# A change to a kernel

A Trainium2 kernel in raw Bass. Each change is traced through the code before it is run; then its result is given, and at the end why.

## The inputs

The reference program's inputs, by name, type and shape:

~~~text
L0_attn_hidden_states: float32 [4, 256, 512]
L0_attn_Wq: float32 [4096, 512]
L0_attn_bq: float32 [4096]
L0_attn_Wk: float32 [1024, 512]
L0_attn_bk: float32 [1024]
L0_attn_Wv: float32 [1024, 512]
L0_attn_bv: float32 [1024]
L0_attn_Wo: float32 [512, 4096]
L0_attn_M: float32 [8, 128, 128]
L0_attn_z: float32 [8, 128]
L0_ffn_W_base: float32 [512, 512]
L0_ffn_b_base: float32 [512]
L0_ffn_W_router: float32 [8, 512]
L0_ffn_A: float32 [8, 16, 512]
L0_ffn_B: float32 [8, 512, 16]
L1_attn_in_proj_w: float32 [18560, 512]
L1_attn_conv_w: float32 [10240, 1, 4]
L1_attn_conv_b: float32 [10240]
L1_attn_dt_bias: float32 [128]
L1_attn_A_log: float32 [128]
L1_attn_D: float32 [128]
L1_attn_norm_w: float32 [8192]
L1_attn_out_proj_w: float32 [512, 8192]
L1_ffn_W_up: float32 [512, 512]
L1_ffn_gate_w: float32 [4, 512]
L1_ffn_expert_bias: float32 [4]
L1_ffn_lora_A: float32 [4, 8, 512]
L1_ffn_lora_B: float32 [4, 512, 8]
~~~

## The kernel

This version passes the check below. Parts that the changes do not touch are left out, as marked.

~~~python
import concourse.bass as bass
import numpy as np
from concourse import mybir
from contextlib import ExitStack
F32 = mybir.dt.float32
F32R = mybir.dt.float32r
ALU = mybir.AluOpType
ACT = mybir.ActivationFunctionType
AX = mybir.AxisListType
P = 128
TOKENS, DIM = 1024, 512
NT = TOKENS // P
KT = DIM // P
HALF = 512
SEQS, CHUNKS = 4, 2
# ... lines 16 to 18 left out
SH, SP_, SG = 128, 64, 8
GH = SH // SG
UH = GH // 2
CT = UH * SP_ // P
INTER = SH * SP_
CONV_TILES = 2 + 2 * CT
PROJ_TILES = 2 + 4 * CT
TAPS = 4
# ... lines 27 to 30 left out
def f(ap):
    return ap.bitcast(F32)
def taken(nc, sems, name):
    sems.append(nc.alloc_semaphore(name))
    return sems[-1]
def give_back(nc, sems):
    nc.clear_and_free_semaphores(list(sems))
    nc.all_engine_barrier()
    sems.clear()
def mixer_kernel(nc, x_in, wq, bq, wo, mt, z, ffn0, ffn1, w_in, w_dt, par, dt_bias, a_log, w_out, out):
    sems = []
    with ExitStack() as ctx:
# ... lines 43 to 55 stand in the diff
            x = inner.enter_context(nc.sbuf_tensor("x", [P, NT, DIM], F32))
            n, ssm_norm = (Norm(nc, inner, sems, tag, x, ident, bank) for tag in ("e0n", "pn"))
            with ExitStack() as weights:
                w = ExpertWeights(nc, weights, sems, "e0", *ffn0, experts=8, rank=16)
# ... lines 60 to 70 stand in the diff
        n = Norm(nc, ctx, sems, "e1n", x, ident, bank)
        combine_block(nc, sems, x, x_saved, acc, ssum, w, n)
        experts_block(nc, sems, "e1", x, xh, xl, ident, bank, w, n, experts=4, rank=8, top2=False, scaling=1.0,
                      split_low=True, out=out)
class Norm:
    def __init__(self, nc, ctx, sems, tag, x, ident, bank):
        self.x, self.ident, self.bank = x, ident, bank
        def sb(name, shape, dt=F32):
            return ctx.enter_context(nc.sbuf_tensor(f"{tag}_{name}", shape, dt))
        def sem(name):
            return taken(nc, sems, (f"{tag}_{name}"))
# ... lines 82 to 94 left out
def rsqrt_vector(nc, dve, link, small, sd_ready, waits=1):
# ... lines 96 to 101 left out
def norm_vector(nc, dve, n, xh, xl, loaded=None):
    count = [0]
    def link(ins):
        count[0] += 1
        ins.then_inc(n.chain, 1)
        dve.wait_ge(n.chain, count[0])
# ... lines 108 to 113 left out
        last = nc.vector.bn_aggr(n.mv[:, t, :], n.stats[:, t, :])
# ... lines 115 to 117 left out
    link(nc.vector.scalar_tensor_tensor(out=n.small[:, 4, :], in0=n.mv[:, :, 0], scalar=-1.0,
                                        in1=n.small[:, 5, :], op0=ALU.mult, op1=ALU.mult))
# ... lines 120 to 126 left out
    for t in range(NT):
# ... lines 128 to 130 left out
        cols = slice(t * P, (t + 1) * P)
        nc.vector.tensor_tensor(xl[:, :, cols], n.bank[:, t % 2, :].rearrange("p (k c) -> p k c", k=KT),
                                f(xh[:, :, cols]), ALU.subtract).then_inc(n.lo_ready, 1)
def norm_scalar(nc, act, n, xh, between=None, after=None):
# ... lines 135 to 144 left out
def norm_tensor(nc, pe, n, after=None):
# ... lines 146 to 159 left out
def attention_block(nc, sems, x, xh, xl, ident, bank, x_in, wq, bq, wo, mt, z, next_weights, next_norm):
    with ExitStack() as ctx:
        def sb(name, shape, dt=F32):
            return ctx.enter_context(nc.sbuf_tensor("a_" + name, shape, dt))
        def sem(name):
            return taken(nc, sems, ("a_" + name))
# ... lines 166 to 172 left out
        mt_sb = sb("mt", [P, AH, P])
# ... lines 174 to 207 left out
        with nc.Block() as block:
# ... lines 209 to 227 left out
            def _(pool):
                nc.gpsimd.memset(ident[:], 1.0).then_inc(zeroed, 1)
                pool.wait_ge(zeroed, 1)
                nc.gpsimd.affine_select(out=ident[:], in_=ident[:], compare_op=ALU.is_equal, fill=0.0, base=0,
                                        pattern=[[-1, P]], channel_multiplier=1).then_inc(ident_ready, 1)
# ... lines 233 to 293 left out
                def link(ins):
                    count[0] += 1
                    ins.then_inc(chain, 1)
                    dve.wait_ge(chain, count[0])
# ... lines 298 to 376 left out
class ExpertWeights:
# ... lines 378 to 380 left out
        def sb(name, shape, dt=F32):
            return ctx.enter_context(nc.sbuf_tensor(f"{tag}_{name}", shape, dt))
        self.base = [sb("wb_raw", [P, KT, DIM]), sb("wb_h", [P, KT, DIM], F32R), sb("wb_l", [P, KT, DIM], F32R)]
        self.a = [sb("wa_raw", [P, KT, AW]), sb("wa_h", [P, KT, AW], F32R), sb("wa_l", [P, KT, AW], F32R)]
        self.b = [sb("b_raw", [self.ER, DIM]), sb("b_h", [self.ER, DIM], F32R), sb("b_l", [self.ER, DIM], F32R)]
        self.bias = sb("bias", [P, bias.shape[-1]])
# ... lines 387 to 392 left out
    def load(self, sp):
        w_base, w_a, w_router, w_b, bias = self.sources
# ... lines 395 to 409 left out
def experts_block(nc, sems, tag, x, xh, xl, ident, bank, w, n, *, experts, rank, top2, scaling, split_low=False,
# ... lines 411 to 413 left out
    with ExitStack() as ctx:
        def sb(name, shape, dt=F32):
            return ctx.enter_context(nc.sbuf_tensor(f"{tag}_{name}", shape, dt))
        def sem(name):
            return taken(nc, sems, (f"{tag}_{name}"))
# ... lines 419 to 437 left out
        stored = sem("stored")
        chain = sem("chain")
        with nc.Block() as block:
# ... lines 441 to 477 left out
                def link(ins):
                    count[0] += 1
                    ins.then_inc(chain, 1)
                    dve.wait_ge(chain, count[0])
# ... lines 482 to 538 left out
            def _(pe):
                def base(t):
# ... lines 541 to 569 left out
                for t in range(NT):
                    hf, cols = t // (NT // 2), slice(t % (NT // 2) * P, (t % (NT // 2) + 1) * P)
                    pe.wait_ge(hwt_ready, hf + 1)
                    three_pass(nc, bank[:, 4 + t % 4, :], hwt_h[:, hf, cols], hwt_l[:, hf, cols],
                               b_h[:], b_l[:], False, True).then_inc(out_done, 1)
                    if 4 <= t + 3 < NT:
                        base(t + 3)
def project_half(nc, bank, w_h, w_l, xh, xl, j, hf):
    cols = slice(hf * HALF, (hf + 1) * HALF)
    for k in range(KT):
# ... lines 580 to 586 stand in the diff
        def sb(name, shape, dt=F32):
            return ctx.enter_context(nc.sbuf_tensor("p_" + name, shape, dt))
        def sem(name):
            return taken(nc, sems, ("p_" + name))
        w_raw = sb("w_raw", [P, KT, SH])
        w_h = sb("w_h", [P, KT, SH], F32R)
        w_l = sb("w_l", [P, KT, SH], F32R)
        bias = sb("bias", [P, 1])
# ... lines 595 to 597 left out
        e = sb("e", [P, TOKENS])
        r = sb("r", [P, TOKENS])
        w2 = sb("w2", [P, TOKENS])
        q = sb("q", [P, TOKENS])
        dt = sb("dt", [P, TOKENS])
# ... lines 603 to 614 stand in the diff
        w_ready = sem("w_ready")
        a_ready = sem("a_ready")
        dt_mm = sem("dt_mm")
        positive_ready = sem("positive_ready")
# ... lines 619 to 625 stand in the diff
        tiles_hi = sem("tiles_hi")
# ... lines 627 to 629 left out
        with nc.Block() as block:
            @block.sync
            def _(sp):
                sp.dma_start(w_raw[:], w_dt).then_inc(w_loaded, 16)
                sp.dma_start(bias[:], dt_bias).then_inc(w_loaded, 16)
                sp.dma_start(alog[:], a_log).then_inc(w_loaded, 16)
                for j in range(2):
# ... lines 637 to 648 stand in the diff
                pool.wait_ge(tiles_hi, 1)
                nc.gpsimd.tensor_tensor(tile_l[:], tile_raw[:, 0:2, :, :], f(tile_h[:]),
                                        ALU.subtract).then_inc(tiles_split, 1)
            @block.scalar
            def _(act):
                norm_scalar(nc, act, n, xh)
                act.wait_ge(tiles_loaded, 32)
                nc.scalar.activation(tile_h[:], tile_raw[:, 0:2, :, :], ACT.Copy).then_inc(tiles_hi, 1)
                act.wait_ge(w_loaded, 48)
                nc.scalar.activation(a_pos[:], alog[:], ACT.Exp).then_inc(a_ready, 1)
# ... lines 659 to 671 left out
            def _(dve):
                count = [0]
                def link(ins):
                    count[0] += 1
                    ins.then_inc(chain, 1)
                    dve.wait_ge(chain, count[0])
# ... lines 678 to 693 left out
                link(nc.vector.scalar_tensor_tensor(out=dt[:], in0=q[:], scalar=2.0, in1=positive[:],
                                                    op0=ALU.mult, op1=ALU.add))
                dve.wait_ge(a_ready, 1)
                link(nc.vector.tensor_scalar(adt[:], dt[:], a_pos[:, 0:1], None, ALU.mult))
                dve.wait_ge(consts, 1)
                for t in range(NT):
# ... lines 700 to 713 stand in the diff
            @block.tensor
            def _(pe):
# ... lines 716 to 718 left out
                for hf in range(2):
                    cols = slice(hf * HALF, (hf + 1) * HALF)
                    for k in range(KT):
                        last = three_pass(nc, bank[:, 2 + hf, :], w_h[:, k, :], w_l[:, k, :], xh[:, k, cols],
                                          xl[:, k, cols], k == 0, k == KT - 1)
                last.then_inc(dt_mm, 1)
                pe.wait_ge(tiles_split, 1)
                for hf in range(2):
# ... lines 727 to 738 stand in the diff
            return ctx.enter_context(nc.sbuf_tensor("m_" + name, shape, dt))
        def sem(name):
            return taken(nc, sems, ("m_" + name))
        CW = UH * P
        XW = UH * SP_
# ... lines 744 to 751 stand in the diff
        c_cm = sb("c_cm", [P, TOKENS])
        xc = sb("xc", [P, CT, TOKENS])
# ... lines 754 to 768 stand in the diff
        sq_acc = sb("sq_acc", [P, NT, P])
# ... lines 770 to 775 left out
        wo_l = sb("wo_l", [P, CT, DIM], F32R)
# ... lines 777 to 783 stand in the diff
        w_split = sem("w_split")
        wo_loaded = [sem(f"wo_loaded{i}") for i in range(WO_BUFS)]
        wo_split = sem("wo_split")
        half_done = sem("half_done")
        gate_end = sem("gate_end")
        proj_done = sem("proj_done")
        first_tap = sem("first_tap")
# ... lines 791 to 806 stand in the diff
        xdt_ready = sem("xdt_ready")
# ... lines 808 to 810 left out
        y_ready = sem("y_ready")
        sq_ready = sem("sq_ready")
        sq_summed = sem("sq_summed")
        units_ready = sem("units_ready")
# ... lines 815 to 821 left out
        acc_added = sem("acc_added")
        dve_chain = sem("dve_chain")
        C_PER, G_PER = CONV_TILES, 2 * CT
        def tiles(half):
            found = [("conv", i) for i in range(2)] if half == 0 else []
            found += [("conv", 2 + half * CT + i) for i in range(CT)] + [("gate", half * CT + i) for i in range(CT)]
            base = 0 if half == 0 else 2 + 2 * CT
            return [(base + i, kind, i_kind) for i, (kind, i_kind) in enumerate(found)]
        def nth(g, half, t, back=0):
            return g * (2 * NT) + (max(half * NT + t + 1 - back, 0) + START)
        def tile_nth(g, j, back=0):
# ... lines 833 to 839 stand in the diff
            return n, n + 1
        def both(pair):
            return bank[:, pair:pair + 2, :].rearrange("p a c -> p (a c)")
        with nc.Block() as block:
            @block.sync
            def _(sp):
# ... lines 846 to 857 left out
                def group(g, last_group):
                    for half in range(2):
                        for i, (j, _, _) in enumerate(tiles(half)):
                            load = j + W_BUFS
                            if load < PROJ_TILES or not last_group:
                                sp.wait_ge(w_split, g * PROJ_TILES + load + 1)
                                src = (w_in[g, load] if load < PROJ_TILES else w_in[g + 1, load - PROJ_TILES])
                                sp.dma_start(w_raw[:, j % W_BUFS, :, :], src).then_inc(w_loaded[j % W_BUFS], 16)
                            ct = i - len(tiles(half)) + CT + 2
                            if 0 <= ct < CT:
                                k = half * CT + ct
                                sp.wait_ge(wo_split, g * 2 * CT + k + 1)
                                sp.dma_start(wo_raw[:, k % WO_BUFS, :], w_out[g, k]).then_inc(wo_loaded[k % WO_BUFS], 16)
                with sp.Fori(0, SG - 1) as g:
                    group(g, False)
                group(SG - 1, True)
# ... lines 874 to 891 stand in the diff
                                            f(w_h[:, j % 2, :, :]), ALU.subtract).then_inc(w_split, 1)
                def group(g, last_group):
                    for half in range(2):
                        for j, _, _ in tiles(half)[2:]:
                            w_low(g, j)
                        for t in range(NT):
# ... lines 898 to 900 left out
                            for i in ([0] if t == 0 else []) + ([t + 1] if t + 1 < NT else []):
                                if i % CHUNKS == 0:
                                    pool.wait_ge(xdt_ready, nth(g, half, i))
# ... lines 904 to 928 left out
                group(SG - 1, True)
# ... lines 930 to 938 stand in the diff
                                         ACT.Copy).then_inc(w_hi, 1)
# ... lines 940 to 946 stand in the diff
                            nc.scalar.activation(conv[:, c % 2, :], both(2 * (j % 2)), ACT.Identity,
                                                 bias=par_g[:, w + TAPS:w + TAPS + 1],
                                                 scale=par_g[:, w + TAPS - 1:w + TAPS]).then_inc(first_tap, 1)
                        def silu(c):
# ... lines 951 to 975 stand in the diff
                                tap(j, c)
                            else:
                                nc.scalar.activation(gate[:, c % CT, :], both(2 * (j % 2)),
                                                     ACT.Silu).then_inc(gate_done, 1)
                            if i + 2 < len(todo):
                                w_high(g, todo[i + 2][0])
# ... lines 982 to 1012 stand in the diff
                            t = i - 1
                            if t % CHUNKS == 0:
                                act.wait_ge(b_stage, nth(g, half, t))
                                nc.scalar.activation(state[:], bank[:, 6, :], ACT.Copy).then_inc(state_ready, 1)
# ... lines 1017 to 1029 stand in the diff
                                nc.scalar.activation(gate[:, c % CT, HALF:], bank[:, 2 * (j % 2) + 1, :],
                                                     ACT.Silu).then_inc(gate_end, 1)
# ... lines 1032 to 1035 left out
            def _(dve):
                def load_par(g):
                    nc.vector.tensor_copy(par_g[:], par_all[:, bass.ds(g, 1), :].rearrange("p a b -> p (a b)")
# ... lines 1039 to 1051 stand in the diff
                        chain[0] += 1
                        ins.then_inc(dve_chain, 1)
                        dve.wait_ge(dve_chain, g * DVE_CHAIN + chain[0])
                    dve.wait_ge(par_ready, g + 1)
# ... lines 1056 to 1061 stand in the diff
                            if kind != "conv":
                                continue
                            dve.wait_ge(first_tap, g * C_PER + c + 1)
                            src = bank[:, 2 * (j % 2):2 * (j % 2) + 2, :].rearrange("p a (b l) -> p (a b) l", b=2)
                            dst = conv[:, c % 2, :].rearrange("p (b l) -> p b l", b=SEQS)
# ... lines 1067 to 1075 left out
                        if half == 0:
                            dve.wait_ge(cb_done, g + 1)
                            nc.vector.tensor_tensor(cb[:], bank[:, 4:6, :].rearrange("p a (b c) -> p (a b) c", c=P),
                                                    causal[:].unsqueeze(1).to_broadcast([P, NT, P]),
                                                    ALU.mult).then_inc(cb_ready, 1)
                            dve.wait_ge(cb_ready, g + 1)
                        dve.wait_ge(out_done, nth(g, half, -1))
                        for ct in range(CT):
# ... lines 1084 to 1087 left out
                            link(nc.vector.tensor_scalar(raw, raw, par_g[:, nw:nw + 1], None, ALU.mult))
                            link(nc.vector.tensor_copy(wo_h[:, ct, :], raw))
                            nc.vector.tensor_tensor(wo_l[:, ct, :], raw, f(wo_h[:, ct, :]),
# ... lines 1091 to 1100 stand in the diff
                                last = nc.vector.scalar_tensor_tensor(
                                    out=y[:, t % 2, ct, :], in0=xc[:, ct, t * P:(t + 1) * P],
                                    scalar=par_g[:, d:d + 1], in1=rest[:, ct, :], op0=ALU.mult, op1=ALU.add)
                            return last
                        for i in range(NT + 2):
# ... lines 1106 to 1111 stand in the diff
                                    y[:, t % 2, :, :],
                                    bank[:, 6 if t == 1 else 3, :].rearrange("p (c l) -> p c l", c=CT),
                                    e_all[:, :, b * P:(b + 1) * P], ALU.mult))
                                link(add_dx(t, y[:, t % 2, :, :]))
                            if i < NT:
                                dve.wait_ge(x_turned, nth(g, half, i))
                                dve.wait_ge(b_stage, nth(g, half, i, 2))
# ... lines 1119 to 1123 left out
                            if 1 <= i <= NT:
                                t = i - 1
                                cols = slice(t * P, (t + 1) * P)
# ... lines 1127 to 1162 left out
            def _(pe):
                def project(g, j, halves=2):
                    pe.wait_ge(w_split, g * PROJ_TILES + j + 1 + W_BUFS)
                    project_half(nc, bank, w_h, w_l, xh, xl, j, 0).then_inc(half_done, 1)
                    if halves == 2:
                        project_half(nc, bank, w_h, w_l, xh, xl, j, 1).then_inc(proj_done, 1)
# ... lines 1169 to 1182 stand in the diff
                                last = nc.tensor.transpose(bank[:, 7 if i < 2 else 2, ct * P:(ct + 1) * P],
                                                           xc[:, ct, i * P:(i + 1) * P], ident[:])
                            last.then_inc(x_turned, 1)
                        for i, (j, kind, c) in enumerate(todo):
                            if i == 1:
                                pe.wait_ge(xdt_ready, nth(g, half, -1))
                                pe.wait_ge(y_ready, nth(g, half, -1))
                            elif i > 1:
                                _, kind2, c2 = todo[i - 2]
                                pe.wait_ge(*((conv_done, conv_nth(g, c2)) if kind2 == "conv" else
# ... lines 1193 to 1210 stand in the diff
                                    cols = slice(t * P, (t + 1) * P)
                                    last = nc.tensor.matmul(bank[:, 4 + t // 4, (t % 4) * P:(t % 4 + 1) * P],
# ... lines 1213 to 1229 stand in the diff
                            pe.wait_ge(state_ready, g * NT + half * (NT // 2) + t // 2 + 1)
                            pe.wait_ge(y_ready, nth(g, half, t, 2))
                            if t == 3:
                                pe.wait_ge(gate_end, g * 2 + half + 1)
                            for ct in range(CT):
                                last = nc.tensor.matmul(bank[:, 6 if t == 1 else 3, ct * P:(ct + 1) * P],
                                                        state[:, ct * P:(ct + 1) * P],
# ... lines 1237 to 1250 stand in the diff
                                pe.wait_ge(xdt_ready, nth(g, half, t))
                                pe.wait_ge(y_ready, nth(g, half, t, 2))
                                for h in range(UH):
                                    row = (h % 2) * SP_
# ... lines 1255 to 1258 left out
                                if t % CHUNKS == 0:
                                    if t == 2:
                                        pe.wait_ge(y_ready, nth(g, half, 1))
# ... lines 1262 to 1265 left out
                            if i == 1:
                                turn_x(1)
                                j = todo[-1][0]
                                project_half(nc, bank, w_h, w_l, xh, xl, j, 1).then_inc(proj_done, 1)
                            if i == 2:
                                from_state(1)
# ... lines 1272 to 1278 stand in the diff
                                pe.wait_ge(zl_ready, nth(g, half, t))
                                pe.wait_ge(acc_added, nth(g, half, t, 1))
                                if t == 0:
                                    pe.wait_ge(wo_split, g * 2 * CT + half * CT + CT + WO_BUFS)
                                for ct in range(CT):
# ... lines 1284 to 1292 left out
                for t in range(NT):
# ... lines 1294 to 1300 stand in the diff
def combine_block(nc, sems, x, x_saved, acc, ssum, next_weights, next_norm):
    with ExitStack() as ctx:
        small = ctx.enter_context(nc.sbuf_tensor("c_small", [P, 6, NT], F32))
        x_loaded = [taken(nc, sems, f"c_x_loaded{t}") for t in range(NT)]
        var_ready = taken(nc, sems, ("c_var_ready"))
        sd_ready = taken(nc, sems, ("c_sd_ready"))
        chain = taken(nc, sems, ("c_chain"))
# ... lines 1308 to 1324 left out
                def link(ins):
                    count[0] += 1
                    ins.then_inc(chain, 1)
                    dve.wait_ge(chain, count[0])
# ... lines 1329 to 1342 left out
def _layout(i):
# ... lines 1344 to 1350 left out
    w_in = np.concatenate([bs, cs, xs[:, :CT], gates[:, :CT], xs[:, CT:], gates[:, CT:]], 1)
# ... lines 1352 to 1384 left out
~~~

## The check

Each version is built for the chip and then run in the instruction-level simulator with its race detector on. The run must end, and the outputs must be finite and agree with the reference within bounds. A version can fail by a data race, a semaphore race, a deadlock, NaN or inf, wrong values, a read of memory that it has not written, or a refusal by the build. The simulator fills memory that was never written with NaN and refuses most reads of bytes that still belong to an earlier tile. The race detector takes semaphore waits and drains, with what follows from them, as order. Queue order serves between TensorE's matmuls and transposes, except in the row-tile case below; on another engine it does not order a compute instruction's write after an earlier compute instruction's read, whatever the distance. It also counts as data races, when nothing orders them, two engines on one PSUM bank and 32-partition quadrant, reads included; two matmuls from different row tiles of one tiling mode into one bank and quadrant; and two Pool instructions in which different Q7 cores both read or both write the same 16 partitions, the cores being counted from each operand's start partition. A wait on an engine's compute instruction covers its earlier compute instructions. Most reads of SBUF or PSUM bytes last written under another tensor's name are refused, padding included.

## Change 1, to the kernel above

~~~diff
--- before.py
+++ after.py
@@ -43,13 +43,14 @@
         def sb(name, shape, dt=F32):
             return ctx.enter_context(nc.sbuf_tensor(name, shape, dt))
         x_saved = nc.dram_tensor("x_saved", (P, NT, DIM), F32, kind="Internal").ap()
-        ncs_dram = nc.dram_tensor("ncs_split", (2, SH, TOKENS), F32, kind="Internal").ap()
-        ecs_dram = nc.dram_tensor("ecs_split", (2, SH, SEQS * P), F32, kind="Internal").ap()
+        ncs_dram = nc.dram_tensor("ncs_rows", (NT, SH, P), F32, kind="Internal").ap()
+        ecs_dram = nc.dram_tensor("ecs_rows", (SH, SEQS * P), F32, kind="Internal").ap()
         bank = ctx.enter_context(nc.psum_tensor("bank", [P, 8, HALF], F32))
         ident = sb("ident", [P, P])
         xh = sb("xh", [P, KT, TOKENS], F32R)
         xl = sb("xl", [P, KT, TOKENS], F32R)
         dt_tok = sb("dt_tok", [P, NT, SH])
+        ncs_tok = sb("ncs_tok", [P, NT, SH])
         to_end = sb("to_end", [P, SEQS, SH])
         w_bufs = sb("w_raw", [P, W_BUFS, KT, P]), sb("w_h", [P, 2, KT, P], F32R), sb("w_l", [P, 2, KT, P], F32R)
         with ExitStack() as inner:
@@ -60,11 +61,12 @@
                 attention_block(nc, sems, x, xh, xl, ident, bank, x_in, wq, bq, wo, mt, z, w, n)
                 experts_block(nc, sems, "e0", x, xh, xl, ident, bank, w, n, experts=8, rank=16, top2=True,
                               scaling=2.0, next_norm=ssm_norm)
-            ssm_prepare(nc, sems, x, ssm_norm, x_saved, ident, bank, xh, xl, dt_tok, to_end, w_dt, dt_bias, a_log,
+            ssm_prepare(nc, sems, x, ssm_norm, x_saved, ident, bank, xh, xl, dt_tok, ncs_tok, to_end, w_dt, dt_bias, a_log,
                         ncs_dram, ecs_dram, w_bufs, w_in)
             give_back(nc, sems)
         acc, ssum = sb("acc", [P, NT, DIM]), sb("ssum", [P, NT])
-        ssm_scan(nc, sems, ident, bank, acc, ssum, xh, xl, dt_tok, to_end, w_bufs, w_in, par, w_out, ncs_dram, ecs_dram)
+        ssm_scan(nc, sems, ident, bank, acc, ssum, xh, xl, dt_tok, ncs_tok, to_end, w_bufs, w_in, par, w_out, ncs_dram,
+                 ecs_dram)
         give_back(nc, sems)
         x = sb("x2", [P, NT, DIM])
         w = ExpertWeights(nc, ctx, sems, "e1", *ffn1, experts=4, rank=8)
@@ -580,7 +582,7 @@
         last = three_pass(nc, bank[:, 2 * (j % 2) + hf, :], w_h[:, j % 2, k, :], w_l[:, j % 2, k, :],
                           xh[:, k, cols], xl[:, k, cols], k == 0, k == KT - 1)
     return last
-def ssm_prepare(nc, sems, x, n, x_saved, ident, bank, xh, xl, dt_tok, to_end, w_dt, dt_bias, a_log, ncs_dram,
+def ssm_prepare(nc, sems, x, n, x_saved, ident, bank, xh, xl, dt_tok, ncs_tok, to_end, w_dt, dt_bias, a_log, ncs_dram,
                 ecs_dram, w_bufs, w_in):
     tile_raw, tile_h, tile_l = w_bufs
     with ExitStack() as ctx:
@@ -603,12 +605,8 @@
         adt = sb("adt", [P, TOKENS])
         ones = sb("ones", [P, P])
         ncs = sb("ncs", [P, TOKENS])
-        ncs_h = sb("ncs_h", [P, TOKENS], F32R)
-        ncs_l = sb("ncs_l", [P, TOKENS], F32R)
         neg_last = sb("neg_last", [P, SEQS])
         ecs = sb("ecs", [P, SEQS, P])
-        ecs_h = sb("ecs_h", [P, SEQS, P], F32R)
-        ecs_l = sb("ecs_l", [P, SEQS, P], F32R)
         end = sb("end", [P, SEQS, P])
         w_loaded = sem("w_loaded")
         consts = sem("consts")
@@ -619,7 +617,6 @@
         e_ready = sem("e_ready")
         ncs_ready = sem("ncs_ready")
         exps_ready = sem("exps_ready")
-        ecs_ready = sem("ecs_ready")
         turned = sem("turned")
         stored = sem("stored")
         tiles_loaded = sem("tiles_loaded")
@@ -637,12 +634,11 @@
                     sp.dma_start(tile_raw[:, j, :, :], w_in[0, j]).then_inc(tiles_loaded, 16)
                 sp.dma_start(x_saved, x[:]).then_inc(stored, 16)
                 sp.wait_ge(ncs_ready, 1)
-                sp.dma_start(ncs_dram[0], f(ncs_h[:])).then_inc(stored, 16)
-                sp.dma_start(ncs_dram[1], f(ncs_l[:])).then_inc(stored, 16)
-                sp.wait_ge(ecs_ready, 1)
-                sp.dma_start(ecs_dram[0], f(ecs_h[:]).rearrange("p a b -> p (a b)")).then_inc(stored, 16)
-                sp.dma_start(ecs_dram[1], f(ecs_l[:]).rearrange("p a b -> p (a b)")).then_inc(stored, 16)
-                sp.wait_ge(stored, 80)
+                sp.dma_start(ncs_dram.rearrange("t h s -> h t s"),
+                             ncs[:].rearrange("p (t s) -> p t s", t=NT)).then_inc(stored, 16)
+                sp.wait_ge(exps_ready, 1)
+                sp.dma_start(ecs_dram, ecs[:].rearrange("p a b -> p (a b)")).then_inc(stored, 16)
+                sp.wait_ge(stored, 48)
             @block.gpsimd
             def _(pool):
                 nc.gpsimd.memset(ones[:], 1.0).then_inc(consts, 1)
@@ -700,14 +696,11 @@
                     cols = slice(t * P, (t + 1) * P)
                     last = nc.vector.tensor_tensor_scan(ncs[:, cols], ones[:], adt[:, cols], 0.0, ALU.mult, ALU.add)
                 link(last)
-                link(nc.vector.tensor_copy(ncs_h[:], ncs[:]))
-                nc.vector.tensor_tensor(ncs_l[:], ncs[:], f(ncs_h[:]), ALU.subtract)
                 v = ncs[:].rearrange("p (b c s) -> p b c s", b=SEQS, c=CHUNKS)
                 nc.vector.tensor_scalar(neg_last[:], v[:, :, 0, P - 1], -1.0, None, ALU.mult).then_inc(ncs_ready, 1)
-                dve.wait_ge(exps_ready, 1)
-                link(nc.vector.tensor_copy(ecs_h[:], ecs[:]))
-                nc.vector.tensor_tensor(ecs_l[:], ecs[:], f(ecs_h[:]), ALU.subtract).then_inc(ecs_ready, 1)
                 dve.wait_ge(turned, 1)
+                nc.vector.tensor_copy(ncs_tok[:].rearrange("p t h -> p (t h)"),
+                                      bank[:, 2:4, :].rearrange("p a c -> p (a c)"))
                 nc.vector.tensor_copy(dt_tok[:].rearrange("p t h -> p (t h)"),
                                       bank[:, 4:6, :].rearrange("p a c -> p (a c)"))
                 nc.vector.tensor_copy(to_end[:].rearrange("p t h -> p (t h)"), bank[:, 6, :])
@@ -727,12 +720,13 @@
                     project_half(nc, bank, tile_h, tile_l, xh, xl, 0, hf)
                 pe.wait_ge(exps_ready, 1)
                 for t in range(NT):
-                    nc.tensor.transpose(bank[:, 4 + t // 4, (t % 4) * P:(t % 4 + 1) * P], dt[:, t * P:(t + 1) * P],
-                                        ident[:])
+                    cols = slice((t % 4) * P, (t % 4 + 1) * P)
+                    nc.tensor.transpose(bank[:, 4 + t // 4, cols], dt[:, t * P:(t + 1) * P], ident[:])
+                    nc.tensor.transpose(bank[:, 2 + t // 4, cols], ncs[:, t * P:(t + 1) * P], ident[:])
                 for b in range(SEQS):
                     last = nc.tensor.transpose(bank[:, 6, b * P:(b + 1) * P], end[:, b, :], ident[:])
                 last.then_inc(turned, 1)
-def ssm_scan(nc, sems, ident, bank, acc, ssum, xh, xl, dt_tok, to_end, w_bufs, w_in, par, w_out, ncs_dram,
+def ssm_scan(nc, sems, ident, bank, acc, ssum, xh, xl, dt_tok, ncs_tok, to_end, w_bufs, w_in, par, w_out, ncs_dram,
              ecs_dram):
     with ExitStack() as ctx:
         def sb(name, shape, dt=F32):
@@ -744,8 +738,6 @@
         par_all = sb("par_all", [P, SG, PAR])
         par_g = sb("par_g", [P, PAR])
         causal = sb("causal", [P, P])
-        head_cols = sb("head_cols", [2 * UH, CT, P], F32R)
-        head_f = sb("head_f", [2 * UH, UH])
         w_raw, w_h, w_l = w_bufs
         conv = sb("conv", [P, 2, TOKENS])
         b_cm = sb("b_cm", [P, TOKENS])
@@ -754,15 +746,14 @@
         gate = sb("gate", [P, CT, TOKENS])
         cb = sb("cb", [P, NT, P])
         b_tok = sb("b_tok", [P, SEQS, P])
-        own = sb("own", [2 * UH + 2, NT, P], F32R)
-        rows = sb("rows", [2 * UH + 2, 2, CW], F32R)
+        rows = sb("rows", [P, 2, CW])
         mt = sb("mt", [P, 2, UH, P])
         dt_u = sb("dt_u", [P, NT, UH])
+        ncs_u = sb("ncs_u", [P, NT, UH])
         end_u = sb("end_u", [P, SEQS, UH])
         xdt = sb("xdt", [P, 2, XW])
         xdd = sb("xdd", [P, XW])
         state = sb("state", [P, XW])
-        e_rows = sb("e_rows", [2 * UH, SEQS * P], F32R)
         e_all = sb("e_all", [P, CT, SEQS * P])
         y = sb("y", [P, 2, CT, P])
         ysq = sb("ysq", [P, CT, P])
@@ -777,7 +768,6 @@
         acc_zeroed = sem("acc_zeroed")
         par_loaded = sem("par_loaded")
         pool_built = sem("pool_built")
-        consts_ready = sem("consts_ready")
         par_ready = sem("par_ready")
         w_loaded = [sem(f"w_loaded{i}") for i in range(W_BUFS)]
         w_hi = sem("w_hi")
@@ -791,16 +781,12 @@
         conv_done = sem("conv_done")
         gate_done = sem("gate_done")
         silu_done = sem("silu_done")
-        own_loaded = sem("own_loaded")
         rows_loaded = [sem(f"rows_loaded{i}") for i in range(2)]
+        e_loaded = sem("e_loaded")
         cb_done = sem("cb_done")
         cb_ready = sem("cb_ready")
         b_turned = sem("b_turned")
         b_tok_ready = sem("b_tok_ready")
-        e_done = sem("e_done")
-        e_read = sem("e_read")
-        diff_done = sem("diff_done")
-        diff_read = sem("diff_read")
         decay_ready = sem("decay_ready")
         mt_ready = sem("mt_ready")
         x_turned = sem("x_turned")
@@ -833,7 +819,7 @@
             return g * PROJ_TILES + (max(j + 1 - back, 0) + START)
         def conv_nth(g, c, back=0):
             return g * C_PER + (max(c + 1 - back, 0) + START)
-        started = [half_done, proj_done, silu_done, conv_done, diff_done, diff_read, decay_ready, mt_ready, x_turned,
+        started = [half_done, proj_done, silu_done, conv_done, decay_ready, mt_ready, x_turned,
                    xdt_ready, b_stage, y_ready, sq_ready, sq_summed, z_ready, zh_ready, zl_ready, out_done, acc_added]
         def next_tiles(half):
             n = tiles(half)[-1][0] + 1
@@ -874,18 +860,10 @@
             @block.gpsimd
             def _(pool):
                 nc.gpsimd.memset(ones[:], 1.0)
-                nc.gpsimd.memset(f(own[:]), -1.0)
-                nc.gpsimd.memset(f(rows[:]), 0.0)
-                nc.gpsimd.memset(head_f[:], 0.0)
                 nc.gpsimd.memset(causal[:], 1.0).then_inc(pool_built, 1)
                 pool.wait_ge(pool_built, 1)
                 nc.gpsimd.affine_select(out=causal[:], in_=causal[:], compare_op=ALU.is_ge, fill=0.0, base=0,
-                                        pattern=[[1, P]], channel_multiplier=-1)
-                for part in range(2):
-                    last = nc.gpsimd.affine_select(out=head_f[:], in_=head_f[:], compare_op=ALU.not_equal, fill=1.0,
-                                                   base=-part * UH, pattern=[[-1, UH]], channel_multiplier=1)
-                    last.then_inc(pool_built, 1)
-                    pool.wait_ge(pool_built, 2 + part)
+                                        pattern=[[1, P]], channel_multiplier=-1).then_inc(pool_built, 1)
                 def w_low(g, j):
                     pool.wait_ge(w_hi, g * PROJ_TILES + j + 1)
                     nc.gpsimd.tensor_tensor(w_l[:, j % 2, :, :], w_raw[:, j % W_BUFS, :, :],
@@ -930,9 +908,16 @@
             @block.scalar
             def _(act):
                 def load_rows(g, half, t):
-                    dst = f(rows[2 * UH:2 * UH + 2, t % 2, :]).rearrange("p (h c) -> p h c", h=UH)
-                    src = ncs_dram[:, bass.ds(g * GH + half * UH, UH), t * P:(t + 1) * P]
-                    act.dma_start(dst, src).then_inc(rows_loaded[t % 2], 16)
+                    act.wait_ge(decay_ready, nth(g, half, t, 2))
+                    src = ncs_dram[t, bass.ds(g * GH + half * UH, UH), :].rearrange("h s -> (h s)")
+                    act.dma_start(rows[:, t % 2, :], src.unsqueeze(0).to_broadcast([P, CW])
+                                  ).then_inc(rows_loaded[t % 2], 16)
+                def load_e(g, half):
+                    act.wait_ge(y_ready, nth(g, half, -1))
+                    for part in range(2):
+                        src = ecs_dram[bass.ds(g * GH + half * UH, UH), :].rearrange("(c two) x -> two c x", two=2)
+                        act.dma_start(e_all[part * SP_:(part + 1) * SP_, :, :],
+                                      src[part].unsqueeze(0).to_broadcast([SP_, CT, SEQS * P])).then_inc(e_loaded, 16)
                 def w_high(g, j):
                     act.wait_ge(w_loaded[j % W_BUFS], (g * (PROJ_TILES // W_BUFS) + j // W_BUFS + 1) * 16)
                     nc.scalar.activation(w_h[:, j % 2, :, :], w_raw[:, j % W_BUFS, :, :],
@@ -940,7 +925,6 @@
                 def group(g, last_group):
                     for half in range(2):
                         todo = tiles(half)
-                        heads = bass.ds(g * GH + half * UH, UH)
                         def tap(j, c):
                             act.wait_ge(silu_done, conv_nth(g, c, 2))
                             w = c * (TAPS + 1)
@@ -951,25 +935,22 @@
                             act.wait_ge(conv_done, conv_nth(g, c))
                             dst = b_cm[:] if c == 0 else c_cm[:] if c == 1 else xc[:, (c - 2) % CT, :]
                             nc.scalar.activation(dst, conv[:, c % 2, :], ACT.Silu).then_inc(silu_done, 1)
-                        def decay_start(i):
-                            act.wait_ge(diff_done, nth(g, half, i))
+                        def decay(i):
+                            act.wait_ge(rows_loaded[i % 2], (g * NT + half * (NT // 2) + i // 2 + 1) * 16)
+                            act.wait_ge(units_ready, g * 2 + half + 1)
                             act.wait_ge(b_stage, nth(g, half, i, 2))
-                            nc.scalar.activation(mt[:, i % 2, :, :].rearrange("p h c -> p (h c)"),
-                                                 both(4 if i == 0 else 0), ACT.Relu, scale=-1.0).then_inc(diff_read, 1)
-                        def decay_end(i):
-                            act.wait_ge(diff_read, nth(g, half, i))
-                            nc.scalar.activation(mt[:, i % 2, :, :], mt[:, i % 2, :, :], ACT.Exp,
-                                                 scale=-1.0).then_inc(decay_ready, 1)
-                            if i + 2 < NT:
-                                load_rows(g, half, i + 2)
+                            for h in range(UH):
+                                last = nc.scalar.activation(mt[:, i % 2, h, :], rows[:, i % 2, h * P:(h + 1) * P],
+                                                            ACT.Exp, bias=ncs_u[:, i, h:h + 1], scale=-1.0)
+                            last.then_inc(decay_ready, 1)
                         act.wait_ge(par_ready, g + 1)
                         for i, (j, kind, c) in enumerate(todo):
                             if i == len(todo) - 1:
                                 act.wait_ge(half_done, tile_nth(g, j))
                                 nc.scalar.activation(gate[:, c % CT, 0:HALF], bank[:, 2 * (j % 2), :],
                                                      ACT.Silu).then_inc(gate_done, 1)
-                                decay_start(1)
-                                decay_end(1)
+                                load_rows(g, half, 2)
+                                decay(1)
                                 continue
                             act.wait_ge(proj_done, tile_nth(g, j))
                             if kind == "conv":
@@ -982,31 +963,20 @@
                             if i >= 1 and todo[i - 1][1] == "conv":
                                 silu(todo[i - 1][2])
                             if i == 0:
-                                act.wait_ge(consts_ready, 1)
-                                for part in range(2):
-                                    act.dma_start(f(own[part * UH:(part + 1) * UH, :, :]),
-                                                  ncs_dram[part, heads, :].rearrange("h (t c) -> h t c", t=NT)
-                                                  ).then_inc(own_loaded, 16)
-                                    act.dma_start(f(e_rows[part * UH:(part + 1) * UH, :]),
-                                                  ecs_dram[part, heads, :]).then_inc(own_loaded, 16)
+                                load_e(g, half)
                                 load_rows(g, half, 0)
                                 load_rows(g, half, 1)
-                            if i in E_AFTER:
-                                for ct in E_AFTER[i]:
-                                    act.wait_ge(e_done, g * 2 * CT + half * CT + ct + 1)
-                                    nc.scalar.activation(e_all[:, ct, :], bank[:, 6 + ct % 2, :],
-                                                         ACT.Copy).then_inc(e_read, 1)
                             if half == 0 and i == B_TOK_AFTER:
                                 act.wait_ge(b_turned, g + 1)
                                 nc.scalar.activation(b_tok[:], bank[:, 6, :].rearrange("p (b s) -> p b s", b=SEQS),
                                                      ACT.Copy).then_inc(b_tok_ready, 1)
                             if i == len(todo) - 3:
-                                decay_start(0)
-                                decay_end(0)
+                                decay(0)
                         for i in range(1, NT + 1):
                             if 2 < i < NT:
-                                decay_start(i)
-                                decay_end(i)
+                                if i + 1 < NT:
+                                    load_rows(g, half, i + 1)
+                                decay(i)
                             if i == NT - 1 and (half == 0 or not last_group):
                                 for j in next_tiles(half):
                                     w_high(g, j)
@@ -1017,13 +987,12 @@
                             act.wait_ge(y_ready, nth(g, half, t))
                             act.wait_ge(sq_summed, nth(g, half, t, 1))
                             nc.scalar.activation(ysq[:], y[:, t % 2, :, :], ACT.Square).then_inc(sq_ready, 1)
-                            if i == 1:
-                                decay_start(2)
                             act.wait_ge(z_ready, nth(g, half, t))
                             act.wait_ge(out_done, nth(g, half, t, 2))
                             nc.scalar.activation(z_h[:, t % 2, :, :], zg[:], ACT.Copy).then_inc(zh_ready, 1)
                             if i == 1:
-                                decay_end(2)
+                                load_rows(g, half, 3)
+                                decay(2)
                             if i == 2:
                                 j, _, c = todo[-1]
                                 act.wait_ge(proj_done, tile_nth(g, j))
@@ -1039,13 +1008,7 @@
                                           ).then_inc(par_ready, 1)
                 dve.wait_ge(par_loaded, 16)
                 load_par(0)
-                dve.wait_ge(pool_built, 3)
-                nc.vector.tensor_copy(head_cols[:].rearrange("k c (a b) -> k (c a) b", b=SP_),
-                                      head_f[:].unsqueeze(2).to_broadcast([2 * UH, UH, SP_]))
-                for buf in range(2):
-                    last = nc.vector.tensor_copy(rows[0:2 * UH, buf, :].rearrange("k (h c) -> k h c", h=UH),
-                                                 head_f[:].unsqueeze(2).to_broadcast([2 * UH, UH, P]))
-                last.then_inc(consts_ready, 1)
+                dve.wait_ge(pool_built, 2)
                 def group(g, last_group):
                     chain = [0]
                     def link(ins):
@@ -1056,6 +1019,7 @@
                     for half in range(2):
                         heads = bass.ds(g * GH + half * UH, UH)
                         nc.vector.tensor_copy(dt_u[:], dt_tok[:, :, heads])
+                        nc.vector.tensor_copy(ncs_u[:], ncs_tok[:, :, heads])
                         nc.vector.tensor_copy(end_u[:], to_end[:, :, heads]).then_inc(units_ready, 1)
                         dve.wait_ge(units_ready, g * 2 + half + 1)
                         for j, kind, c in tiles(half):
@@ -1091,10 +1055,10 @@
                                                     ALU.subtract).then_inc(wo_split, 1)
                         def mask(i):
                             dve.wait_ge(decay_ready, nth(g, half, i))
-                            nc.vector.tensor_tensor(
-                                mt[:, i % 2, :, :], mt[:, i % 2, :, :],
-                                cb[:, i, :].unsqueeze(1).to_broadcast([P, UH, P]),
-                                ALU.mult).then_inc(mt_ready, 1)
+                            nc.vector.scalar_tensor_tensor(
+                                out=mt[:, i % 2, :, :], in0=mt[:, i % 2, :, :], scalar=1.0,
+                                in1=cb[:, i, :].unsqueeze(1).to_broadcast([P, UH, P]),
+                                op0=ALU.min, op1=ALU.mult).then_inc(mt_ready, 1)
                         def add_dx(t, rest):
                             for ct in range(CT):
                                 d = CONV_TILES * (TAPS + 1) + half * CT + ct
@@ -1106,6 +1070,7 @@
                             if i >= 2 and i % 2 == 0 and i <= NT:
                                 t = i - 1
                                 dve.wait_ge(off_done, g * NT + half * (NT // 2) + t // 2 + 1)
+                                dve.wait_ge(e_loaded, (g * 2 + half + 1) * 32)
                                 dve.wait_ge(sq_ready, nth(g, half, t, 2))
                                 b = t // CHUNKS
                                 link(nc.vector.tensor_tensor(
@@ -1169,14 +1134,6 @@
                 def group(g, last_group):
                     for half in range(2):
                         todo = tiles(half)
-                        def differences(i):
-                            pe.wait_ge(rows_loaded[i % 2], (g * NT + half * (NT // 2) + i // 2 + 1) * 16)
-                            pe.wait_ge(diff_read, nth(g, half, i, 1))
-                            for hf in range(2):
-                                last = nc.tensor.matmul(bank[:, (4 if i == 0 else 0) + hf, :], own[:, i, :],
-                                                        rows[:, i % 2, hf * HALF:(hf + 1) * HALF],
-                                                        start=True, stop=True)
-                            last.then_inc(diff_done, 1)
                         def turn_x(i):
                             pe.wait_ge(xdt_ready, nth(g, half, i, 1))
                             for ct in range(CT):
@@ -1193,18 +1150,6 @@
                                              (gate_done, g * G_PER + c2 + 1)))
                             if i > 0:
                                 project(g, j, halves=2 if i < len(todo) - 1 else 1)
-                            if i in E_AFTER:
-                                for ct in E_AFTER[i]:
-                                    k = half * CT + ct
-                                    if ct == 0:
-                                        pe.wait_ge(consts_ready, 1)
-                                        pe.wait_ge(own_loaded, (g * 2 + half + 1) * 64)
-                                        pe.wait_ge(y_ready, nth(g, half, -1))
-                                        pe.wait_ge(acc_added, nth(g, half, -1))
-                                    if ct >= 2:
-                                        pe.wait_ge(e_read, g * 2 * CT + k - 1)
-                                    nc.tensor.matmul(bank[:, 6 + ct % 2, :], head_cols[:, ct, :], e_rows[:],
-                                                     start=True, stop=True).then_inc(e_done, 1)
                             if half == 0 and i == CB_AFTER:
                                 pe.wait_ge(silu_done, conv_nth(g, 1))
                                 for t in range(NT):
@@ -1213,17 +1158,13 @@
                                                             b_cm[:, cols], c_cm[:, cols], start=True, stop=True)
                                 last.then_inc(cb_done, 1)
                             if half == 0 and i == B_TOK_AFTER:
-                                pe.wait_ge(e_read, g * 2 * CT + CT)
                                 for b in range(SEQS):
                                     first = b * CHUNKS * P
                                     last = nc.tensor.transpose(bank[:, 6, b * P:(b + 1) * P],
                                                                b_cm[:, first:first + P], ident[:])
                                 last.then_inc(b_turned, 1)
                             if i == len(todo) - 3:
-                                if half == 0:
-                                    pe.wait_ge(cb_ready, g + 1)
-                                differences(0)
-                                pe.wait_ge(e_read, g * 2 * CT + half * CT + CT)
+                                pe.wait_ge(acc_added, nth(g, half, -1))
                                 pe.wait_ge(silu_done, conv_nth(g, 1 + half * CT + CT))
                                 turn_x(0)
                         def from_state(t):
@@ -1237,14 +1178,10 @@
                                                         c_cm[:, t * P:(t + 1) * P], start=True, stop=True)
                             last.then_inc(off_done, 1)
                         for i in range(1, NT + 2):
-                            if i == 1:
-                                pe.wait_ge(gate_done, g * G_PER + half * CT + CT - 1)
-                                if half == 0:
-                                    pe.wait_ge(b_tok_ready, g + 1)
-                            if i < NT:
-                                differences(i)
-                                if i > 2:
-                                    turn_x(i)
+                            if i == 1 and half == 0:
+                                pe.wait_ge(b_tok_ready, g + 1)
+                            if 2 < i < NT:
+                                turn_x(i)
                             if i <= NT:
                                 t = i - 1
                                 pe.wait_ge(mt_ready, nth(g, half, t))
@@ -1272,7 +1209,6 @@
                                 pe.wait_ge(gate_done, g * G_PER + half * CT + CT)
                                 turn_x(2)
                             if i == NT + 1 and (half == 0 or not last_group):
-                                pe.wait_ge(diff_read, nth(g, half, NT - 1))
                                 project(g, next_tiles(half)[0])
                             if i >= 2:
                                 t = i - 2
@@ -1294,7 +1230,6 @@
                     last = nc.tensor.matmul(bank[:, 3, t:t + 1], sq_acc[:, t, :], ones[:], start=True, stop=True)
                 last.then_inc(ssum_done, 1)
 W_BUFS, WO_BUFS = 3, 2
-E_AFTER = {2: (0, 1), 3: (2, 3)}
 CB_AFTER, B_TOK_AFTER = 4, 5
 POOL_CHAIN = 2 * NT * 2
 DVE_CHAIN = CONV_TILES * (TAPS - 2) + 2 * 2 * CT + 2 * NT
~~~

### Trace

1. Hunks in order.
- DRAM tensors become `ncs_rows (NT, SH, P)` and `ecs_rows (SH, 512)`; `ncs_tok [P, NT, SH]` is new.
- `ssm_prepare` and `ssm_scan` take `ncs_tok`.
- The h/l splits and `ecs_ready` go; there are two stores and `stored` is awaited at 48.
- DVE copies banks 2-3 to `ncs_tok`; PE transposes `ncs` into banks 2-3.
- Scan drops `head_cols`, `head_f`, `own`, `e_rows`, `consts_ready`, `own_loaded`, `e_done`, `e_read`, `diff_done` and `diff_read`; `rows` becomes `[P, 2, CW]`; `ncs_u` and `e_loaded` are new.
- Pool loses memsets and selects; `pool_built` is awaited at 2.
- ACT gets a new `load_rows`, `load_e` and `decay`.
- DVE adds the `ncs_u` copy, `ALU.min` in `mask` and an `e_loaded` wait.
- PE loses the differences, the E matmuls and several waits, and gains an `acc_added` wait.

2. Sizes: SG=8, GH=16, UH=8, CT=4, CW=1024, NT=8. Scan loses 2048+32+4096+2048 bytes per partition and gains 4096+256, so it shrinks. The attention and expert phases gain 4096; their totals include left-out tensors and cannot be formed.

3. Prepare. Stores: x, ncs and ecs give 3*16=48, matching the wait. `ncs` is stored after `ncs_ready`, which sits on the instruction behind `link(last)`. `ecs` is stored after `exps_ready`, the same wait that covered the old DVE read. The DRAM view "t h s -> h t s" pairs with the source "p (t s) -> p t s", so the shapes are 128x8x128 on both sides.

4. Do the `ncs` transposes hit live PSUM? Banks 2-3 held the dt projection. `dt` and `adt` derive from it, then `ncs`, then the exponentials, and PE issues after `pe.wait_ge(exps_ready, 1)`. The ACT lines between are left out, but the values form that chain. The tile projection uses banks 0-1. t=0 goes to bank 2 columns 0-127, t=7 to bank 3 columns 384-511, so the copy gives `ncs_tok[token, t, head]`. `turned` on the last transpose covers both sets.

5. `load_rows` slots. Half 0, t=0 or 1, waits for START+16g, all older decays. t=2 comes after `decay(0)` and waits for one more; t=3 needs `decay(1)`, already issued. At i=3, t=4 needs `decay(2)`; at i=6, t=7 needs `decay(5)`; i=7 loads nothing. Half 1, t=0 waits for count 7, which is decay 6, the last user of slot 0. No load waits on something later in ACT's queue. Each slot gets 4 loads per half, and the wait `(g*8 + half*4 + i//2 + 1)*16` agrees: g=0, half 1, i=6 gives 128, the eighth load. Each load follows a decay that consumed the previous one, so the count has one DMA in flight.

6. `decay` operands. The bias is a `[P,1]` fp32 column, legal on ScalarE. `ncs_u` is written ahead of the `units_ready` increment, which ACT awaits. Can DVE overwrite `ncs_u` for half 1 while `decay(7)` reads it? DVE ran `mask(7)` first, with `dve.wait_ge(decay_ready, nth(g, half, i))`, so that order holds. `mt` slot reuse still has `b_stage` back 2.

7. Formula. Formerly the matmul gave ncs[s]-ncs[c], and two activations gave exp(min(0, that)). Now `scale=-1.0` with the bias gives exp(ncs[s]-ncs[c]) and `ALU.min` with 1.0 clamps it: the same value. Above the causal boundary the exponent is positive and can exceed 88 if dt times a sums far enough in 128 tokens. Then `mt` holds inf until min turns it into 1, and `cb` zero finishes it. No NaN can arise, since min precedes the multiply. Whether an inf occurs depends on inputs not printed, and whether a transient one is objected to is not shown. The output stays finite. This remains an open risk.

8. `load_e`. Source head is 2c+two, and part p lands on partitions 64p to 64p+63. The old `head_cols` put head 2ct+a on columns 64a to 64a+63, the same map. All 128 partitions and four ct are written. Two DMAs give 32 per half, and DVE waits `(g*2+half+1)*32`. WAR: ACT waits `y_ready` of the previous half's t=7; DVE reads `e_all` for t=7 at i=8 at the head of the iteration, before it finishes that y. ACT itself already waited for that count in its own tail, so no cycle forms.

9. Banks 4-5 after the removed waits. `differences(0)` had `cb_ready` in front. The next writer into them would be y(0) or an output whose bank line is left out; y(0) waits `mt_ready`, and `mask(0)` stands behind the cb read on DVE. The CB matmuls at i=4 formerly followed the E block's `acc_added` wait at i=2. Is the previous half's output read still covered? ACT's printed loop has no accumulate and Pool cannot read PSUM, so the PSUM read should be DVE's, although its lines are left out. At i=2 PE waits `conv_done` of c=0 in the new group, a DVE increment behind the old group's work. That supplies the order.

10. Banks 6-7. `turn_x(0)` writes bank 7 and is now led by `acc_added` nth(-1) and `xdt_ready`. The `b_tok` transposes write bank 6 at i=5; the older state read in bank 6 was awaited by `from_state(7)` through `state_ready`, and the t=1 read lies behind `y_ready(-1)`. The e_read waits had guarded only E results, which are gone.

11. Banks 0-1. The removed `gate_done` wait (CT-1) protected `differences(1)` against tile 8 of half 0. Next writer there: project j=10 at i=NT+1, with banks 0-1. `turn_x(2)` waited for `gate_done` at CT, beyond CT-1, so the ACT read is complete. The `diff_read` wait has no remaining reader. `turn_x(3)` to `turn_x(7)` keep bank 2 with `xdt_ready` back 1.

12. Constants. `pool_built` now gets 1 from the memset and 1 from the select, so the wait of 2 is met. No printed line still names a removed semaphore. Scalar min and tensor multiply is a plain `scalar_tensor_tensor`; both SBUF inputs start at partition 0.

13. Weighing: no race, missing count or bad layout turned up. The riskiest new access is the DMA overwrite of `e_all`, closed by `act.wait_ge(y_ready, nth(g, half, -1))`; for `rows` the `decay_ready` wait does it. The remaining doubts are a transient inf in `mt` and the unseen bank lines. The forecast is a pass.

Verdict before the run: it passes the check (chance of passing: 72 in 100).

### Result

The version produced NaN or inf.

~~~text
NonfiniteError: dt.float32@m_rows_set+128:[[2048, 128], [1, 128]]_acted has 28 nonfinite elements, 0.1708984375%
~~~

## Trying a fix

Step 7 names it as its open risk: 28 nonfinite values in the Exp of m_rows+128, which is slot 0, h=1, row stride 2048. `ALU.min` clamps only afterwards. The difference has to be clamped before Exp, which cures every head and both slots.

~~~diff
--- before.py
+++ after.py
@@ -700,6 +700,6 @@
                 nc.vector.tensor_scalar(neg_last[:], v[:, :, 0, P - 1], -1.0, None, ALU.mult).then_inc(ncs_ready, 1)
                 dve.wait_ge(turned, 1)
-                nc.vector.tensor_copy(ncs_tok[:].rearrange("p t h -> p (t h)"),
-                                      bank[:, 2:4, :].rearrange("p a c -> p (a c)"))
+                nc.vector.tensor_scalar(ncs_tok[:].rearrange("p t h -> p (t h)"),
+                                        bank[:, 2:4, :].rearrange("p a c -> p (a c)"), -1.0, None, ALU.mult)
                 nc.vector.tensor_copy(dt_tok[:].rearrange("p t h -> p (t h)"),
                                       bank[:, 4:6, :].rearrange("p a c -> p (a c)"))
@@ -788,4 +788,5 @@
         b_turned = sem("b_turned")
         b_tok_ready = sem("b_tok_ready")
+        diff_read = sem("diff_read")
         decay_ready = sem("decay_ready")
         mt_ready = sem("mt_ready")
@@ -820,5 +821,5 @@
         def conv_nth(g, c, back=0):
             return g * C_PER + (max(c + 1 - back, 0) + START)
-        started = [half_done, proj_done, silu_done, conv_done, decay_ready, mt_ready, x_turned,
+        started = [half_done, proj_done, silu_done, conv_done, diff_read, decay_ready, mt_ready, x_turned,
                    xdt_ready, b_stage, y_ready, sq_ready, sq_summed, z_ready, zh_ready, zl_ready, out_done, acc_added]
         def next_tiles(half):
@@ -942,6 +943,9 @@
                             for h in range(UH):
                                 last = nc.scalar.activation(mt[:, i % 2, h, :], rows[:, i % 2, h * P:(h + 1) * P],
-                                                            ACT.Exp, bias=ncs_u[:, i, h:h + 1], scale=-1.0)
-                            last.then_inc(decay_ready, 1)
+                                                            ACT.Relu, bias=ncs_u[:, i, h:h + 1], scale=1.0)
+                            last.then_inc(diff_read, 1)
+                            act.wait_ge(diff_read, nth(g, half, i))
+                            nc.scalar.activation(mt[:, i % 2, :, :], mt[:, i % 2, :, :], ACT.Exp,
+                                                 scale=-1.0).then_inc(decay_ready, 1)
                         act.wait_ge(par_ready, g + 1)
                         for i, (j, kind, c) in enumerate(todo):
~~~

With `ncs_tok` negated, Relu gives max(ncs[c]-ncs[s], 0), and Exp with scale -1.0 stays at or below about 1. One `diff_read` increment per `decay` matches `nth`, and the wait orders all eight Relu writes before the Exp. `decay_ready` still covers the reads of `rows` and `ncs_u`. The `min` in `mask` becomes harmless. The risks are the left-out use of `started` and a later race that the NaN check hid. Chance of passing: 82 in 100.

The patched version passed the check.

The run confirms that the check accepts the version with the Relu clamp ahead of Exp; the patched version was not run on a chip. This cures the fault: the overflowing exponent is no longer computed. It gives up the change's exponential straight from `rows`, adding one activation and one wait per `decay`. `ALU.min` in `mask` is now redundant and could go; no run tested any hunk alone.

## Why change 1 failed

The rule is that a value on the way to an output must be finite too: the message names the result of an activation. `ncs` rises along the tokens, so the part that `causal` masks has a positive exponent, and fp32 ends near exp(88.7). Before the change, `ACT.Relu, scale=-1.0` ahead of the negative exponential kept that exponent at or below zero.

On a chip (not run) the harm is unlikely. If Exp saturates to +inf or to a large finite value and min gives 1, the zero mask gives 0.

The trace in hindsight. Step 7 reached the place and then let it go, with "whether a transient one is objected to is not shown". The check lists "NaN or inf" as a failure without limiting it to the outputs, so this doubt should have weighed against a pass; the message then settled it. The same step called the new form "the same value", which holds only after `ALU.min`, while the intermediate differs. The removed `ACT.Relu` ahead of `ACT.Exp` was the printed sign that the old code kept the exponent from going positive.

The input magnitudes are not printed, so overflow was not certain. It was still the one concrete failure path found, and step 13 weighed it as a "transient inf" beneath a pass.

Step 9 takes `conv_done` as a DVE increment although the line that increments it is left out, so that closure was inferred. The slot counts of step 5 recount correctly. The trace named no second fault, and the run of the patched version showed none.

To carry over. When a change moves a clamp from before an exponential to after it, bound the exponent over every element computed, masked ones included. Under a check that rejects inf on the way, a later min or zero mask does not help.
